# A change to a kernel

A Trainium2 kernel in raw Bass. Each change is traced through the code before it is run; then its result is given, and at the end why.

## The inputs

From the reference program:

~~~python
kernel_name = 'mk_decoder_postln_d1_seqx_r8_a095b8'
~~~

The reference program's inputs, by name, type and shape:

~~~text
x: float32 [4, 512, 128]
ctx_1024: float32 [4, 77, 128]
L0_attn_Wq: float32 [128, 128]
L0_attn_bq: float32 [128]
L0_attn_Wk: float32 [128, 128]
L0_attn_bk: float32 [128]
L0_attn_Wv: float32 [128, 128]
L0_attn_bv: float32 [128]
L0_attn_Wpos: float32 [128, 128]
L0_attn_Wf: float32 [128, 128]
L0_attn_bf: float32 [128]
L0_attn_u: float32 [16, 8]
L0_attn_v: float32 [16, 8]
L0_attn_gamma: float32 [128]
L0_attn_beta: float32 [128]
L0_xattn_wq: float32 [128, 128]
L0_xattn_wk: float32 [128, 128]
L0_xattn_wv: float32 [128, 128]
L0_xattn_wo: float32 [128, 128]
L0_xattn_bo: float32 [128]
L0_ffn_Wg: float32 [128, 8]
L0_ffn_bg: float32 [8]
L0_ffn_W1: float32 [8, 128, 512]
L0_ffn_b1: float32 [8, 512]
L0_ffn_W2: float32 [8, 512, 128]
L0_ffn_b2: float32 [8, 128]
~~~

## The kernel

This version passes the check below. Parts that the changes do not touch are left out, as marked.

~~~python
from contextlib import ExitStack
import numpy as np
import concourse.bass as bass
from concourse import mybir
F32 = mybir.dt.float32
F32R = mybir.dt.float32r
ALU = mybir.AluOpType
ACT = mybir.ActivationFunctionType
AX_X = mybir.AxisListType.X
P = 128
B, S, D = 4, 512, 128
H, HD = 16, 8
NT = B * S // P
QB = S // P
HG = 4
BAND = 32
M2 = 77
E = 8
HID = 4 * D
EPS = 1e-5
PASSES = (0, 0), (0, 1), (1, 0)
SCALE = float(D) ** -0.5
SCALE2 = float(HD) ** -0.5
ITS = B * HG
UNITS = 4 * QB
# ... lines 26 to 33 stand in the diff
def decoder_kernel(nc, t, out):
    with ExitStack() as ctx:
        def sb(name, shape, dt=F32):
            return ctx.enter_context(nc.sbuf_tensor(name, shape, dt))
        def sem(name):
            return ctx.enter_context(nc.semaphore(name))
        ident = sb("ident", [P, P])
        epsc = sb("epsc", [P, 1])
        attn = sb("attn", [P, NT, D])
        psum = ctx.enter_context(nc.psum_tensor("psum", [P, 8, 512], F32))
        xr = sb("xr", [P, NT, D])
        c = {"ctx": sb("c_ctx", [M2, B, D]), "wf": sb("c_wf", [P, D]), "bf": sb("c_bf", [P, D]),
             "bo": sb("c_bo", [P, D]), "wq2": sb("c_wq2", [P, HG, P]), "wk2": sb("c_wk2", [P, HG, P]),
             "wv2": sb("c_wv2", [P, D]), "wo2": sb("c_wo2", [P, D]), "negc": sb("c_negc", [P, 2])}
        c_loaded = sem("cross_inputs_loaded")
        self_attention(nc, t, ident, epsc, attn, psum, xr, c, c_loaded)
        with ExitStack() as late:
            def lsb(name, shape, dt=F32):
                return late.enter_context(nc.sbuf_tensor(name, shape, dt))
            x2T = lsb("x2T", [P, B * S])
            x2Th = lsb("x2Th", [P, B * S], F32R)
            x2Tl = lsb("x2Tl", [P, B * S], F32R)
            w = ExpertWeights(lsb, sem)
            cross_attention(nc, t, ident, epsc, attn, xr, c, x2T, x2Th, x2Tl, w, psum)
            experts(nc, t, ident, epsc, x2T, x2Th, x2Tl, w, psum, out)
# ... lines 59 to 66 stand in the diff
            return ctx.enter_context(nc.sbuf_tensor(name, shape, dt))
        def sem(name):
            return ctx.enter_context(nc.semaphore(name))
        padded = nc.dram_tensor("bd_rows", (3, 4, S * ROW), F32).ap()
        xnT = sb("xnT", [P, B * S])
        v_all = sb("v_all", [P, NT, D])
        wst = sb("wst", [P, HG, WST])
        bias = sb("bias", [P, HG, 3])
        biasm = sb("biasm", [P, HG, 3])
        lom = sb("lom", [P, 2])
        pos = sb("pos", [P, HG, S], F32R)
        staged = sb("staged", [P, 4, QB, ROW])
        with ExitStack() as ca:
            def sba(name, shape, dt=F32):
                return ca.enter_context(nc.sbuf_tensor(name, shape, dt))
            x = xr
            xh = sba("xh", [P, NT, D])
            st = sba("ln_st", [P, NT, 6])
            mv = sba("ln_mv", [P, NT, 2])
            rstd = sba("ln_rstd", [P, NT])
            gb = sba("gb", [P, 2])
            wv = sba("wv", [P, P])
            bvb = sba("bvb", [P, P])
            wposc = sba("wposc", [P, HG, P])
            peT = sba("peT", [P, S])
            posh = sba("posh", [P, HG, S], F32R)
            x_in = [sem(f"a_x_loaded{q}") for q in range(B)]
            id_in = sem("a_ident_loaded")
            pos_in = sem("a_positions_loaded")
            v_in = sem("a_values_loaded")
            w_in = sem("a_stack_weights_loaded")
            stat = sem("a_stats")
            sq = sem("a_sqrt")
            rs = sem("a_rstd")
            xhs = sem("a_xhat")
            tp = sem("a_transposed")
            xe = sem("a_xnT")
            vp = sem("a_v_psum")
            ve = sem("a_v")
            pp = sem("a_pos_psum")
            ph = sem("a_pos_high")
            pl = sem("a_pos_done")
            bs = sem("a_bias")
            epsm = sem("a_eps")
            warm = sem("a_warm")
            padz = sem("a_pad_zero")
            with nc.Block() as block:
                @block.sync
                def _(sp):
                    for q in (0, 2):
                        sp.dma_start(x[:, 4 * q:4 * q + 4, :],
                                     t["x"][q].rearrange("(p t) d -> p t d", t=QB)).then_inc(x_in[q], 16)
                    for dst, src in ((ident[:], t["ident"]), (gb[:], t["gb"])):
                        sp.dma_start(dst, src).then_inc(id_in, 16)
                    for dst, src in ((wv[:], t["wv"]), (bvb[:], t["bv"].to_broadcast([P, P]))):
                        sp.dma_start(dst, src).then_inc(v_in, 16)
                    sp.dma_start(wst[:], t["wst"].rearrange("g e r -> e g r")).then_inc(w_in, 16)
                @block.scalar
                def _(act):
# ... lines 126 to 128 left out
                    for dst, src in ((peT[:], t["peT"]), (wposc[:], t["wposC"].rearrange("g c r -> c g r")),
                                     (lom[:], t["lom"])):
                        act.dma_start(dst, src).then_inc(pos_in, 16)
# ... lines 132 to 135 left out
                    act.activation(rstd[:], mv[:, :, 1], ACT.Sqrt, bias=epsc[:, 0:1]).then_inc(sq, 1)
# ... lines 137 to 142 left out
                    for q in range(4):
                        act.wait_ge(tp, q + 1)
                        act.activation(xnT[:, q * S:(q + 1) * S].rearrange("e (p t) -> e t p", t=QB),
                                       psum[:, q, :].rearrange("e (t p) -> e t p", t=QB), ACT.Identity,
                                       bias=gb[:, 1:2], scale=gb[:, 0:1]).then_inc(xe, 1)
# ... lines 148 to 150 left out
                    pool.memset(staged[:, :, :, 0:1], 0.0).then_inc(padz, 1)
                    pool.wait_ge(padz, 1)
                @block.vector
                def _(v):
                    for i in range(NT):
                        if i % 4 == 0:
                            v.wait_ge(x_in[i // 4], 16)
                        v.bn_stats(st[:, i, :], x[:, i, :]).then_inc(rs, 1)
                    v.wait_ge(rs, NT)
                    for i in range(NT):
                        v.bn_aggr(mv[:, i, :], st[:, i, :]).then_inc(stat, 1)
                    v.wait_ge(sq, 1)
                    v.reciprocal(rstd[:], rstd[:]).then_inc(rs, 1)
                    v.wait_ge(rs, NT + 1)
                    for i in range(NT):
                        v.tensor_scalar(xh[:, i, :], x[:, i, :], mv[:, i, 0:1], rstd[:, i:i + 1],
                                        ALU.subtract, ALU.mult).then_inc(xhs, 1)
                    for g in range(HG):
                        v.wait_ge(ph, g + 1)
                        v.tensor_tensor(pos[:, g, :], psum[:, 4 + g, :], posh[:, g, :].bitcast(F32),
                                        ALU.subtract).then_inc(pl, 1)
                    v.wait_ge(w_in, 16)
                    v.tensor_tensor(bias[:, :, 0:1], wst[:, :, 2 * P:2 * P + 1], wst[:, :, 2 * P + 3:2 * P + 4],
                                    ALU.add).then_inc(bs, 1)
                    v.tensor_tensor(bias[:, :, 1:2], wst[:, :, 2 * P:2 * P + 1], wst[:, :, 2 * P + 2:2 * P + 3],
                                    ALU.add).then_inc(bs, 1)
                    v.tensor_copy(bias[:, :, 2:3], wst[:, :, 2 * P + 1:2 * P + 2]).then_inc(bs, 1)
                    v.wait_ge(bs, 3)
                    v.tensor_scalar(biasm[:, :, 0:2], bias[:, :, 0:2], lom[:, 0:1], None, ALU.mult).then_inc(bs, 1)
                    v.tensor_scalar(biasm[:, :, 2:3], bias[:, :, 2:3], lom[:, 1:2], None, ALU.mult).then_inc(bs, 1)
                    v.wait_ge(v_in, 32)
                    for q in range(4):
                        v.wait_ge(vp, q + 1)
                        v.tensor_tensor(v_all[:, 4 * q:4 * q + 4, :],
                                        psum[:, q + 4, :].rearrange("p (t d) -> p t d", t=4),
                                        bvb[:].rearrange("p (a d) -> p a d", a=1).to_broadcast([P, 4, D]),
                                        ALU.add).then_inc(ve, 1)
                @block.tensor
                def _(pe):
                    pe.wait_ge(pos_in, 16 * 3)
                    for g in range(HG):
                        pe.matmul(psum[:, 4 + g, :], wposc[:, g, :], peT[:], start=True, stop=True).then_inc(pp, 1)
                    pe.wait_ge(id_in, 32)
                    for q in range(4):
                        pe.wait_ge(xhs, 4 * q + 4)
                        for k in range(4):
                            last = pe.transpose(psum[:, q, k * P:(k + 1) * P], xh[:, 4 * q + k, :], ident[:])
                        last.then_inc(tp, 1)
                    pe.wait_ge(v_in, 32)
                    for q in range(4):
                        pe.wait_ge(xe, q + 1)
                        pe.wait_ge(pl, q + 1)
                        for k in range(4):
                            i = 4 * q + k
                            last = pe.matmul(psum[:, 4 + q, k * P:(k + 1) * P], xnT[:, i * P:(i + 1) * P],
                                             wv[:], start=True, stop=True)
                        last.then_inc(vp, 1)
        hi = sb("hi", [P, 2, S], F32R)
# ... lines 209 to 214 stand in the diff
        probT = sb("probT", [P, 2, 4, QB, P])
        vz = sb("vz", [P, 2, QB, 4, BAND])
        oT = sb("oT", [P, 2, P])
        rinv = sb("rinv", [P, 2, 4])
        minus = sb("minus_ident", [P, P], F32R)
        psA = [psum[:, k, :] for k in range(2)]
        psT = [psum[:, 2 + k, :] for k in range(2)]
        psD = psum[:, 4:6, :]
        psG = psum[:, 6, :]
        psO = psum[:, 7, :]
        s_proj = sem("s_projected")
        s_high = sem("s_high")
        s_stk = sem("s_stacked")
        s_d = sem("s_d_psum")
        s_row = sem("s_d_rows")
        s_row_early = sem("s_d_rows_early")
        w_land = [sem(f"s_rows_written{k}") for k in range(4)]
        r_land = [sem(f"s_bd_read{k}") for k in range(RING)]
        s_ac = sem("s_content")
        s_neg = sem("s_negated")
        s_sub = sem("s_shifted")
        s_tr = sem("s_turned")
        s_exp = sem("s_exp")
        s_pv = sem("s_pv")
        s_oT = sem("s_oT")
        s_trO = sem("s_trO")
        s_rinv = sem("s_rinv")
        s_norm = sem("s_norm")
        s_vz = sem("s_vz")
# ... lines 244 to 258 stand in the diff
        def rows(h):
            return padded[h // 4 % 3, h % 4, :].rearrange("(p c) -> p c", c=QB * ROW)
        def shifted(h):
            return padded[h // 4 % 3, h % 4, S:S + S * S].rearrange("(p c) -> p c", c=QB * S)
        with nc.Block() as block:
            @block.sync
            def _(sp):
                def write(h):
                    last = h // 2 * QB + QB - 1
                    if last < EARLY:
                        sp.wait_ge(s_row, last // 2 + 1)
                        sp.wait_ge(s_row_early, last // 2 + 1)
                    else:
                        sp.wait_ge(s_row, last + 1 - EARLY // 2)
                        if last - QB < EARLY:
                            sp.wait_ge(s_row_early, EARLY // 2)
                    sp.dma_start(rows(h), staged[:, h % 4, :, :].rearrange("p r j -> p (r j)")
                                 ).then_inc(w_land[h % 4], 16)
                for h in range(HEADS):
                    write(h)
                    if h == 7:
                        for dst, src in ((c["wf"][:], t["wf"]), (c["bf"][:], t["bf"].to_broadcast([P, D])),
                                         (c["bo"][:], t["bo"].to_broadcast([P, D])), (c["negc"][:], t["negc"]),
                                         (c["wq2"][:], t["wq2"].rearrange("g e r -> e g r")),
                                         (c["wk2"][:], t["wk2"].rearrange("g e r -> e g r")),
                                         (c["wv2"][:], t["wv2"]), (c["wo2"][:], t["wo2"]),
                                         (c["ctx"][:], t["ctx"].rearrange("b m d -> m b d"))):
                            sp.dma_start(dst, src).then_inc(c_loaded, 16)
            @block.gpsimd
            def _(pool):
                def values(it):
                    b, g = it // HG, it % HG
                    if it >= 2:
                        pool.wait_ge(s_pv, 4 * (it - 1))
                    for j in range(QB):
                        pool.tensor_copy(vz[:, it % 2, j, :, 0:HD],
                                         v_all[:, 4 * b + j, BAND * g:BAND * g + BAND]
                                         .rearrange("p (r d) -> p r d", r=4)).then_inc(s_vz, 1)
                def shift(n):
                    pool.wait_ge(s_neg, n + 1)
# ... lines 299 to 312 stand in the diff
                pool.tensor_tensor(xr[:], xr[:], c["bf"][:].rearrange("p (a d) -> p a d", a=1)
                                   .to_broadcast([P, NT, D]), ALU.add).then_inc(s_xbf, 1)
                pool.wait_ge(s_xbf, 1)
            @block.scalar
            def _(act):
                def high(m, kind, g, bank=psG):
                    col = 1 if kind == FOR_K else 0
                    act.wait_ge(s_proj, m + 1)
                    if m >= 2:
                        act.wait_ge(s_stk, m - 1)
                    act.activation(hi[:, m % 2, :], bank, ACT.Identity, bias=biasm[:, g, kind:kind + 1],
                                   scale=lom[:, col:col + 1]).then_inc(s_high, 1)
                def row_pair(n):
                    it, hp, r = pair_place(n)
                    act.wait_ge(s_d, n + 1)
                    if r == 0 and it:
                        act.wait_ge(w_land[2 * hp], 16 * it)
                        act.wait_ge(w_land[2 * hp + 1], 16 * it)
                    act.activation(staged[:, 2 * hp:2 * hp + 2, r, 1:ROW], psD, ACT.Copy).then_inc(s_row, 1)
                def exp(n):
                    blk = n // 4
                    act.wait_ge(s_tr, n + 1)
                    if n % QB == 0 and blk >= 2:
                        act.wait_ge(s_pv, blk - 1)
                    act.activation(probT[:, blk % 2, n % 4, :, :], psT[n % 2].rearrange("p (j i) -> p j i", j=QB),
                                   ACT.Exp, scale=-1.0).then_inc(s_exp, 1)
                def read(h):
                    act.wait_ge(w_land[h % 4], 16 * (h // 4 + 1))
                    if h >= RING:
                        act.wait_ge(s_neg, QB * (h - RING + 1))
                    act.dma_start(bd[:, h % RING, :, :].rearrange("p r j -> p (r j)"),
                                  shifted(h)).then_inc(r_land[h % RING], 16)
                for m, (kind, it, bank) in enumerate(FIRST_STACKS):
                    high(m, kind, it % HG, bank)
                    if m == 2:
                        row_pair(0)
                for n in range(2, EARLY, 2):
                    row_pair(n)
                for h in range(2):
                    read(h)
                for s in range(N + LAG):
                    it, k = s // UNITS, s % UNITS
                    if k % 2 == 0 and EARLY + s // 2 < N // 2:
                        row_pair(EARLY + s // 2)
                    if s in (0, 2):
                        read(s // 2 + 2)
                    if s > 2 and k % 8 in (0, 6):
                        h = 2 * ((s + 10) // 8) + (k % 8 == 0)
                        if h < HEADS:
                            read(h)
                    if it + 2 < ITS and k == 1:
# ... lines 364 to 380 stand in the diff
                    if r == 1 and it:
                        v.wait_ge(w_land[2 * hp], 16 * it)
                        v.wait_ge(w_land[2 * hp + 1], 16 * it)
                    v.tensor_copy(staged[:, 2 * hp:2 * hp + 2, r, 1:ROW], bank).then_inc(s_row_early, 1)
                def negate(n):
                    v.wait_ge(s_ac, n + 1)
                    h = n // QB
                    if n % QB == 0:
                        v.wait_ge(r_land[h % RING], 16 * (h // RING + 1))
                    if n >= NEGS:
                        v.wait_ge(s_tr, n - NEGS + 1)
                    v.tensor_tensor_reduce(neg[:, n % NEGS, :], psA[n % 2], bd[:, h % RING, n % QB, :], -SCALE,
                                           HUGE, ALU.add, ALU.min, nmax[:, n % NEGS:n % NEGS + 1]).then_inc(s_neg, 1)
                def out_T(blk):
                    v.wait_ge(s_pv, blk + 1)
                    v.tensor_copy(oT[:, blk % 2, :], psO[:, 0:P]).then_inc(s_oT, 1)
                def norm(blk):
                    it, k, h, r = place(QB * blk)
                    b, lane = it // HG, BAND * (it % HG) + HD * h
                    n = psO[:, P:2 * P].rearrange("p (r c) -> p r c", r=4)
                    v.wait_ge(s_trO, blk + 1)
                    v.reciprocal(rinv[:, blk % 2, :].rearrange("p (r a) -> p r a", a=1),
                                 n[:, :, HD:HD + 1]).then_inc(s_rinv, 1)
                    v.wait_ge(s_rinv, blk + 1)
                    v.tensor_tensor(attn[:, QB * b:QB * b + QB, lane:lane + HD], n[:, :, 0:HD],
                                    rinv[:, blk % 2, :].rearrange("p (r a) -> p r a", a=1)
                                    .to_broadcast([P, QB, HD]), ALU.mult).then_inc(s_norm, 1)
                for m, (kind, it, bank) in enumerate(FIRST_STACKS):
                    stack(m, kind, it, bank)
                for n in range(1, EARLY, 2):
                    row_pair(n, psum[:, 2:4, :])
                for s in range(N + 4 + LAG + 4):
                    it, k = s // UNITS, s % UNITS
                    if s < N:
                        negate(s)
                    if it + 2 < ITS and k == 2:
# ... lines 417 to 425 stand in the diff
                        norm((s - 10) // 4)
            @block.tensor
            def _(pe):
                def project(m, kind, it, bank=psG):
                    b, g = it // HG, it % HG
                    if m >= len(FIRST_STACKS):
                        pe.wait_ge(s_stk, m)
                    half = slice(P, 2 * P) if kind == FOR_K else slice(0, P)
                    pe.matmul(bank, wst[:, g, half], xnT[:, S * b:S * b + S], start=True,
                              stop=True).then_inc(s_proj, 1)
                def positions(n, bank=psD):
                    it, hp, r = pair_place(n)
                    if hp == 0 and r == 0:
                        pe.wait_ge(s_stk, 1 if it == 0 else 4 if it == 1 else stack_no(it - 2, FOR_BD) + 1)
                    if n < EARLY and n % 2 and n >= 3:
                        pe.wait_ge(s_row_early, (n - 1) // 2)
                    if n < EARLY and n % 2 == 0 and n:
                        pe.wait_ge(s_row, n // 2)
                    if n >= EARLY:
                        pe.wait_ge(s_row, n - EARLY // 2)
# ... lines 446 to 462 stand in the diff
                        pe.wait_ge(s_sub, n // 2 + 1)
                    else:
                        pe.wait_ge(s_neg, n + 1)
                        pe.wait_ge(neg_eye, 1)
                    if n >= 2:
                        pe.wait_ge(s_exp, n - 1)
                    for j in range(QB):
                        last = pe.matmul(psT[n % 2][:, j * P:(j + 1) * P], neg[:, n % NEGS, j * P:(j + 1) * P],
                                         ident[:], start=j == 0, stop=n % 2 == 1 and j == QB - 1, is_transpose=True)
                    if n % 2 == 0:
                        last = pe.matmul(psT[n % 2].rearrange("k (j q) -> k j q", j=QB),
                                         nmax[:, n % NEGS:n % NEGS + 1].to_broadcast([P, P]),
                                         minus[:].rearrange("k (a q) -> k a q", a=1).to_broadcast([P, QB, P]),
                                         start=False, stop=True)
                    last.then_inc(s_tr, 1)
                def weigh(blk):
                    it, k, h, r = place(QB * blk)
                    pe.wait_ge(s_exp, QB * blk + QB)
                    if blk:
                        pe.wait_ge(s_norm, blk)
                    if k == 0:
                        pe.wait_ge(zeroed, 2)
                        pe.wait_ge(s_vz, 4 * it + 4)
                    for j in range(QB):
                        for r in range(QB):
                            last = pe.matmul(psO[BAND * r:BAND * r + BAND, 0:P], vz[:, it % 2, j, h, :],
                                             probT[:, blk % 2, r, j, :], start=j == 0, stop=j == QB - 1)
                    last.then_inc(s_pv, 1)
                def turn_out(blk):
                    pe.wait_ge(s_oT, blk + 1)
                    pe.transpose(psO[:, P:2 * P], oT[:, blk % 2, :], ident[:]).then_inc(s_trO, 1)
                for m, (kind, it, bank) in enumerate(FIRST_STACKS):
                    project(m, kind, it, bank)
                for n in range(EARLY):
                    positions(n, psum[:, 2:4, :] if n % 2 else psD)
                for s in range(N + 4 + LAG + 4):
                    it, k = s // UNITS, s % UNITS
                    if k % 2 == 0 and EARLY + s // 2 < N // 2:
                        positions(EARLY + s // 2)
                    if s < N:
                        content(s)
                    if LAG <= s < N + LAG:
                        turn(s - LAG)
                    if it + 2 < ITS and k == 0:
# ... lines 507 to 515 stand in the diff
                        turn_out((s - 9) // 4)
CU = 2 * QB
CLEAD = 5
HH = H // 2
def cross_attention(nc, t, ident, epsc, attn, xr, c, x2T, x2Th, x2Tl, w, psum):
    with ExitStack() as ctx:
        def sb(name, shape, dt=F32):
            return ctx.enter_context(nc.sbuf_tensor(name, shape, dt))
        T = QB
        wide = sb("attT", [P, B, S])
        y = sb("y1", [P, NT, D])
        st = sb("st2", [P, NT, 6])
        mv = sb("mv2", [P, NT, 2])
        rstd = sb("rstd2", [P, NT])
        x1 = sb("x1", [P, NT, D])
        x1T = x2T[:].rearrange("p (b i) -> p b i", b=B)
        cT = sb("cT", [P, B, M2])
        q2f = sb("q2f", [P, 2, S])
        q2h = sb("q2h", [P, 2, S], F32R)
        q2s = sb("q2s", [P, B, HG, S], F32R)
        q2w = sb("q2w", [P, 2, HG, P], F32R)
        k2f = sb("k2f", [P, HG, B, M2])
        k2h = sb("k2h", [P, HG, B, M2], F32R)
        k2s = k2h
        k2z = sb("k2z", [P, HG, B, 4, M2], F32R)
        v2o = sb("v2o", [M2, B, H, HD + 1])
        v2z = sb("v2z", [M2, 2, H, BAND])
        pr = sb("pr2", [P, 4, HH, M2])
        mx = sb("mx2", [P, 2, HH])
        pT = sb("pT2", [M2, 2, HH, P])
        o2T = sb("o2T", [P, 2, HG, P])
        rin = sb("rin2", [P, 2, H])
        at2 = attn
        x2 = y
        names = ["zeroed", "attT_ps", "attT", "y_ps", "res", "st", "mv", "sq", "rstd", "x1", "x1bo", "x1T_ps",
                 "x1T", "cT_ps", "cT", "k_ps", "k_full", "k_high", "k_stack", "k_band", "v_ps", "v2", "q_ps", "q_full",
                 "q_high0", "q_high1", "q_stack", "q_tile", "v_tile", "score", "max", "sub", "exp", "turned", "pT", "pv", "oT", "oN_ps", "inv",
                 "at2", "at2T_ps", "at2T", "y2_ps", "res2", "st2", "mv2", "sq2", "rstd2", "x2", "x2T_ps", "x2T", "x2T_high",
                 "x2T_low"]
        s = {n: ctx.enter_context(nc.semaphore("c_" + n)) for n in names}
        def scores_of(u):
            return psum[:, 2 * (u % 2):2 * (u % 2) + 2, 0:4 * M2].rearrange("p g (r m) -> p g r m", r=4)
        bankO, bankN = 6, 7
        with nc.Block() as block:
            @block.sync
            def _(sp):
                w.load_consts(sp, t)
                for e in range(2):
                    w.load(sp, t, e, e)
            @block.gpsimd
            def _(pool):
                pool.memset(k2z[:].bitcast(F32), 0.0).then_inc(s["zeroed"], 1)
                pool.memset(v2z[:], 0.0).then_inc(s["zeroed"], 1)
                pool.memset(v2o[:, :, :, HD:HD + 1], 1.0).then_inc(s["zeroed"], 1)
                pool.wait_ge(s["zeroed"], 3)
                pool.wait_ge(s["k_stack"], 1)
                for r in range(4):
                    rows = slice(BAND * r, BAND * r + BAND)
                    pool.tensor_copy(k2z[rows, :, :, r, :].rearrange("p g b m -> p (g b) m"),
                                     k2s[rows].rearrange("p g b m -> p (g b) m")).then_inc(s["k_band"], 1)
                    pool.wait_ge(s["k_band"], r + 1)
                def bring_q(b, k):
                    pool.wait_ge(s["zeroed"], 3)
# ... lines 579 to 582 left out
                def bring_v(b, k):
                    pool.wait_ge(s["zeroed"], 3)
# ... lines 585 to 588 left out
                def residual(b):
                    pool.tensor_tensor(xr[:, T * b:T * b + T, :], x1[:, T * b:T * b + T, :],
                                       c["bo"][:].rearrange("p (a d) -> p a d", a=1).to_broadcast([P, T, D]),
                                       ALU.add).then_inc(s["x1bo"], 1)
# ... lines 593 to 612 left out
            def _(act):
# ... lines 614 to 620 left out
                for dst, done in ((k2f, s["k_full"]), (k2h, s["k_high"])):
                    act.activation(dst[:].rearrange("p g b m -> p g (b m)"), psum[:, 4:8, 0:B * M2],
                                   ACT.Copy).then_inc(done, 1)
                act.wait_ge(s["mv"], NT)
                act.activation(rstd[:], mv[:, :, 1], ACT.Sqrt, bias=epsc[:, 0:1]).then_inc(s["sq"], 1)
# ... lines 626 to 679 left out
                for b in range(B):
                    if b % 2 == 0:
                        part = slice(b * T, b * T + 2 * T)
                        act.wait_ge(s["mv2"], part.stop)
                        act.activation(rstd[:, part], mv[:, part, 1], ACT.Sqrt,
                                       bias=epsc[:, 0:1]).then_inc(s["sq2"], 1)
                    act.wait_ge(s["x2T_ps"], b + 1)
                    act.activation(x2T[:, S * b:S * b + S], psum[:, 4 + b, :], ACT.Copy).then_inc(s["x2T"], 1)
                    act.activation(x2Th[:, S * b:S * b + S], psum[:, 4 + b, :], ACT.Copy).then_inc(s["x2T_high"], 1)
            @block.vector
            def _(v):
                def residual_and_stats(batches, y_ps, res, stats, ready=None):
                    for b in batches:
# ... lines 693 to 695 left out
                        v.tensor_tensor(y[:, T * b:T * b + T, :], psum[:, b, :].rearrange("p (t d) -> p t d", t=T),
                                        xr[:, T * b:T * b + T, :], ALU.add).then_inc(res, 1)
# ... lines 698 to 704 left out
                def normalise(tiles, dst, sq, inv, done, n=1):
                    v.wait_ge(sq, n)
                    part = slice(tiles.start, tiles.stop)
                    v.reciprocal(rstd[:, part], rstd[:, part]).then_inc(inv, 1)
                    v.wait_ge(inv, n)
                    for i in tiles:
                        v.tensor_scalar(dst[:, i, :], y[:, i, :], mv[:, i, 0:1], rstd[:, i:i + 1],
                                        ALU.subtract, ALU.mult).then_inc(done, 1)
# ... lines 713 to 719 left out
                v.scalar_tensor_tensor(k2s[:].rearrange("p g b m -> p (g b m)"),
                                       k2h[:].rearrange("p g b m -> p (g b m)").bitcast(F32),
                                       c["negc"][:, 1:2], k2f[:].rearrange("p g b m -> p (g b m)"),
                                       ALU.mult, ALU.add).then_inc(s["k_stack"], 1)
                normalise(range(NT), x1, s["sq"], s["rstd"], s["x1"])
                for n in range(B * HG):
# ... lines 726 to 731 left out
                    v.scalar_tensor_tensor(q2s[:, n // HG, n % HG, :], q2h[:, n % 2, :].bitcast(F32),
                                           c["negc"][:, 0:1], q2f[:, n % 2, :], ALU.mult,
                                           ALU.add).then_inc(s["q_stack"], 1)
                def shift(b, u):
# ... lines 736 to 741 left out
                    v.tensor_tensor(pr[:, u % 4, :, :].rearrange("p (g r) m -> p g r m", g=2), scores_of(u),
                                    mx[:, u % 2, :].rearrange("p (g r a) -> p g r a", g=2, a=1)
                                    .to_broadcast([P, 2, 4, M2]), ALU.subtract).then_inc(s["sub"], 1)
# ... lines 745 to 782 left out
                for b in range(B):
                    v.wait_ge(s["x2T_high"], b + 1)
                    v.tensor_tensor(x2Tl[:, S * b:S * b + S], x2T[:, S * b:S * b + S],
                                    x2Th[:, S * b:S * b + S].bitcast(F32), ALU.subtract).then_inc(s["x2T_low"], 1)
            @block.tensor
            def _(pe):
                def turn(bank, src, b, done):
                    for k in range(T):
                        last = pe.transpose(psum[:, bank, k * P:(k + 1) * P], src[:, T * b + k, :], ident[:])
                    last.then_inc(done, 1)
                def times(bank, src, w, done):
                    for k in range(T):
                        last = pe.matmul(psum[:, bank, k * P:(k + 1) * P], src[:, k * P:(k + 1) * P], w,
# ... lines 796 to 852 left out
                def weigh(b, u):
# ... lines 854 to 859 left out
                    for a in range(2):
                        g = 2 * h + a
                        for r in range(4):
                            last = pe.matmul(psum[BAND * r:BAND * r + BAND, bankO, g * P:(g + 1) * P],
# ... lines 864 to 914 left out
class ExpertWeights:
    def __init__(self, sb, sem):
# ... lines 917 to 928 left out
        self.high, self.split_done, self.picked = sem("e_w_high"), sem("e_w_split"), sem("e_pick")
    def load_consts(self, sp, t):
        for dst, src in ((self.wg[:], t["wg"]), (self.bg[:], t["bg"].to_broadcast([P, E])),
                         (self.order[:], t["order"]), (self.b2[:], t["b2"]), (self.pick[:], t["pick"])):
            sp.dma_start(dst, src).then_inc(self.consts_in, 16)
# ... lines 934 to 940 left out
    def split(self, pool, e, par, turn, used=None):
# ... lines 942 to 947 left out
        pool.tensor_copy(self.w1h[:, par, :], self.w1[:, par, :]).then_inc(self.high, 1)
        pool.wait_ge(self.high, 2 * e + 1)
        pool.tensor_tensor(self.w1l[:, par, :], self.w1[:, par, :], self.w1h[:, par, :].bitcast(F32),
                           ALU.subtract).then_inc(self.split_done, 1)
        pool.tensor_copy(self.w2h[:, par, :, :], self.w2[:, par, :, :]).then_inc(self.high, 1)
        pool.wait_ge(self.high, 2 * e + 2)
        pool.tensor_tensor(self.w2l[:, par, :, :], self.w2[:, par, :, :], self.w2h[:, par, :, :].bitcast(F32),
                           ALU.subtract).then_inc(self.split_done, 1)
def experts(nc, t, ident, epsc, x2T, x2Th, x2Tl, w, psum, out):
    with ExitStack() as ctx:
        def sb(name, shape, dt=F32):
            return ctx.enter_context(nc.sbuf_tensor(name, shape, dt))
        def sem(name):
            return ctx.enter_context(nc.semaphore(name))
# ... lines 962 to 971 left out
        selS = sb("selS", [P, B * S], F32R)
        accT = x2T[:].rearrange("p (b i) -> p b i", b=B)
        part = sb("part", [P, 2, S])
        share = sb("share", [P, 2, S])
        hf = sb("hf", [P, C, S])
        hh = sb("hh", [P, 2, C, S], F32R)
        hl = sb("hl", [P, 2, C, S], F32R)
# ... lines 979 to 982 left out
        names = ["zeroed", "gate_step", "gate_exp", "sel_ps", "selS", "share_ps", "share", "hidden_ps", "gelu", "gelu_high", "gelu_low", "out_ps", "weighted",
# ... lines 984 to 988 left out
        with nc.Block() as block:
# ... lines 990 to 1002 left out
            def _(pool):
                pool.memset(selS[:].bitcast(F32), 0.0).then_inc(s["zeroed"], 1)
# ... lines 1005 to 1008 left out
            def _(act):
                act.wait_ge(s["gate_step"], 3)
                act.activation(pr[:], pr[:], ACT.Exp).then_inc(s["gate_exp"], 1)
                def hidden(p, k):
# ... lines 1013 to 1015 left out
                    for c in range(C):
# ... lines 1017 to 1020 left out
                        act.activation(hf[:, c, :], psum[:, c, :], ACT.Gelu_apprx_tanh,
                                       bias=w.b1[:, par, c:c + 1]).then_inc(s["gelu"], 1)
                        if c == 0 and (k >= 2 or not first(p)):
                            act.wait_ge(s["out_ps"], STEPS * p + k - 1)
                        act.activation(hh[:, k % 2, c, :], psum[:, c, :], ACT.Gelu_apprx_tanh,
                                       bias=w.b1[:, par, c:c + 1]).then_inc(s["gelu_high"], 1)
                hidden(0, 0)
                hidden(0, 1)
                act.wait_ge(s["zeroed"], 1)
                for b in range(B):
                    act.wait_ge(s["sel_ps"], b + 1)
                    act.activation(selS[0:2 * E, b * S:(b + 1) * S], psum[0:2 * E, SEL_BANK[b], :],
# ... lines 1033 to 1042 left out
                for part in (slice(0, NT - QB), slice(NT - QB, NT)):
                    act.wait_ge(s["mv"], part.stop)
                    act.activation(rstd[:, part], mv[:, part, 1], ACT.Sqrt, bias=epsc[:, 0:1]).then_inc(s["sq"], 1)
            @block.vector
            def _(v):
# ... lines 1048 to 1058 left out
                def low_chunk(p, k, c):
                    v.wait_ge(s["gelu_high"], C * (STEPS * p + k) + c + 1)
                    v.tensor_tensor(hl[:, k % 2, c, :], hf[:, c, :], hh[:, k % 2, c, :].bitcast(F32),
                                    ALU.subtract).then_inc(s["gelu_low"], 1)
# ... lines 1063 to 1067 left out
                link(v.tensor_tensor(pr[:], psum[:, 0, 0:NT * E].rearrange("p (t e) -> p t e", e=E),
                                     all_tiles(w.bg[:]), ALU.add))
                link(v.tensor_reduce(m[:], pr[:], AX_X, ALU.max))
                link(v.tensor_tensor(pr[:], pr[:], per_tile(m[:]), ALU.subtract))
# ... lines 1072 to 1074 left out
                link(v.tensor_tensor(selp[:, :, E:2 * E], sel[:], selh[:].bitcast(F32), ALU.subtract))
                def add(p, k):
# ... lines 1077 to 1079 left out
                    v.scalar_tensor_tensor(part[:, k % 2, :], psum[:, bankY + k % 2, :],
                                           w.b2[:, bass.ds(2 * p + k // B, 1)], share[:, k % 2, :],
                                           ALU.add, ALU.mult).then_inc(s["weighted"], 1)
                    v.wait_ge(s["weighted"], STEPS * p + k + 1)
                    v.tensor_tensor(accT[:, b, :], accT[:, b, :], part[:, k % 2, :], ALU.add).then_inc(s["acc"], 1)
# ... lines 1085 to 1087 left out
                def slot(p, k):
                    low(p, k)
                    if k:
                        bring(p, k - 1)
                        add(p, k - 1)
                    elif not first(p):
                        bring(p - 1, STEPS - 1)
                        add(p - 1, STEPS - 1)
# ... lines 1096 to 1112 left out
                def normalise(n, tiles):
# ... lines 1114 to 1116 left out
                    for i in range(tiles.start, tiles.stop):
                        v.tensor_scalar(fin[:, i, :], psum[:, i // QB, i % QB * P:(i % QB + 1) * P],
                                        mv[:, i, 0:1], rstd[:, i:i + 1], ALU.subtract,
                                        ALU.mult).then_inc(s["final"], 1)
                others, last = slice(0, NT - QB), slice(NT - QB, NT)
# ... lines 1122 to 1125 left out
                add(PAIRS - 1, STEPS - 1)
# ... lines 1127 to 1131 left out
            def _(pe):
                def hidden(p, k, c):
# ... lines 1134 to 1140 left out
                    for a, x in PASSES:
                        last = pe.matmul(psum[:, c, :], parts[0][a][:, par, c * P:(c + 1) * P],
                                         parts[1][x][:, b * S:(b + 1) * S], start=(a, x) == PASSES[0],
                                         stop=(a, x) == PASSES[-1])
                    last.then_inc(s["hidden_ps"], 1)
                def down(p, k, c):
# ... lines 1147 to 1153 left out
                    if c == C - 1:
                        if b == 0:
                            pe.wait_ge(w.picked, 2 * p + par + 1)
                        pe.matmul(weight[:, k % 2, :], w.pickw[:, par, :], selS[:, b * S:(b + 1) * S],
# ... lines 1158 to 1213 left out
def choose(v, link, gexp, pr, left, hit, sel, m, order, per_tile, all_tiles):
    v.wait_ge(gexp, 1)
    link(v.tensor_reduce(m[:], pr[:], AX_X, ALU.add))
# ... lines 1217 to 1219 left out
    for n in range(2):
# ... lines 1221 to 1225 left out
        link(v.scalar_tensor_tensor(left[:], hit[:], -2.0, left[:], ALU.mult, ALU.add))
    link(v.tensor_scalar(hit[:], left[:], 0.0, None, ALU.is_lt))
    link(v.tensor_tensor(sel[:], pr[:], hit[:], ALU.mult))
    link(v.tensor_reduce(m[:], sel[:], AX_X, ALU.add))
    link(v.tensor_scalar(m[:], m[:], 1e-8, None, ALU.add))
    link(v.reciprocal(m[:], m[:]))
    link(v.tensor_tensor(sel[:], sel[:], per_tile(m[:]), ALU.mult))
def in_bands(a):
    a = np.asarray(a)
    out = np.zeros(a.shape[:-1] + (HG, 4, BAND), a.dtype)
# ... lines 1236 to 1239 left out
def shape_constants():
# ... lines 1241 to 1244 left out
    j = np.arange(S)[None, :]
    peT = np.where(odd, np.cos(j * w), np.sin(j * w))
    row = np.arange(P)[:, None]
    in_band = row % BAND // HD
# ... lines 1249 to 1255 left out
def kernel(x, ctx_1024, L0_attn_Wq, L0_attn_bq, L0_attn_Wk, L0_attn_bk, L0_attn_Wv, L0_attn_bv, L0_attn_Wpos,
# ... lines 1257 to 1265 left out
    arrays = {
        "x": x, "ctx": ctx_1024, "wst": np.concatenate([wq, wk] + cols, axis=2),
        "wposC": posC,
        "gb": np.stack([A(L0_attn_gamma), A(L0_attn_beta)], axis=1),
# ... lines 1270 to 1278 left out
    for name, a in arrays.items():
        a = np.ascontiguousarray(a)
        feed[f"in_{name}"] = a
        t[name] = nc.dram_tensor(f"in_{name}", a.shape, mybir.dt.from_np(a.dtype), kind="ExternalInput").ap()
    out = nc.dram_tensor("out_0", (B, S, D), F32, kind="ExternalOutput").ap()
# ... lines 1284 to 1286 left out
~~~

## The check

Each version is built for the chip and then run in the instruction-level simulator with its race detector on. The run must end, and the outputs must be finite and agree with the reference within bounds. A version can fail by a data race, a semaphore race, a deadlock, NaN or inf, wrong values, a read of memory that it has not written, or a refusal by the build. The simulator fills memory that was never written with NaN and refuses most reads of bytes that still belong to an earlier tile.

## Change 1, to the kernel above

~~~diff
--- before.py
+++ after.py
@@ -26,8 +26,8 @@
 WST = 2 * P + 4
 LAG = 3
 ROW = S + 1
-RING = 6
-NEGS = 8
+RING = 5
+NEGS = 5
 HUGE = 3.4028234663852886e38
 def first(p):
     return isinstance(p, int) and p == 0
@@ -59,8 +59,6 @@
 def place(n):
     it, k = n // UNITS, n % UNITS
     return it, k, k // QB, k % QB
-def every(a, r):
-    return a.rearrange("e (p t) -> e t p", t=QB)[:, r, :]
 def self_attention(nc, t, ident, epsc, attn, psum, xr, c, c_loaded):
     with ExitStack() as ctx:
         def sb(name, shape, dt=F32):
@@ -209,6 +207,7 @@
         qvs = sb("qvs", [P, 2, S], F32R)
         qus = sb("qus", [P, 2, S], F32R)
         ks = sb("ks", [P, 2, S], F32R)
+        ksz = sb("ksz", [P, 2, 4, S], F32R)
         bd = sb("bd", [P, RING, QB, S])
         neg = sb("neg", [P, NEGS, S])
         nmax = sb("nmax", [P, NEGS], F32R)
@@ -244,15 +243,20 @@
         s_xbf = sem("s_xbf")
         zeroed = sem("s_zeroed")
         neg_eye = sem("s_minus_ident")
+        s_kz = sem("s_key_band")
+        kz_zero = sem("s_key_zero")
         N = ITS * UNITS
         HEADS = N // QB
         EARLY = 14
         FOR_BD, FOR_Q, FOR_K = 0, 1, 2
         def stack_of(kind, it):
-            return (qvs, qus, ks)[kind][:, it % 2, :]
+            dst = (qvs, qus, ks)[kind][:, it % 2, :]
+            return dst if kind == FOR_K else dst.rearrange("e (t p) -> e p t", t=QB)
+        def as_stack(kind, a):
+            return a if kind == FOR_K else a.rearrange("e (p t) -> e p t", t=QB)
         FIRST_STACKS = (FOR_BD, 0, psG), (FOR_Q, 0, psA[0]), (FOR_K, 0, psA[1]), (FOR_BD, 1, psO)
         def stack_no(it, kind):
-            return 4 + 3 * it + {FOR_BD: 0, FOR_Q: 1, FOR_K: 2}[kind] - (it == ITS - 2)
+            return 4 + 3 * it + {FOR_BD: 0, FOR_K: 1, FOR_Q: 2}[kind] - (it == ITS - 2)
         def pair_place(n):
             it, k = n // (UNITS // 2), n % (UNITS // 2)
             return it, k // QB, k % QB
@@ -299,14 +303,31 @@
                     pool.tensor_scalar(neg[:, n % NEGS, :], neg[:, n % NEGS, :],
                                        nmax[:, n % NEGS:n % NEGS + 1].bitcast(F32), None,
                                        ALU.subtract).then_inc(s_sub, 1)
+                def key_band(it, h):
+                    if h == 0:
+                        pool.wait_ge(s_stk, 3 if it == 0 else stack_no(it - 1, FOR_K) + 1)
+                        if it >= 2:
+                            pool.wait_ge(s_neg, UNITS * (it - 1))
+                    band = slice(BAND * h, BAND * h + BAND)
+                    pool.tensor_copy(ksz[band, it % 2, h, :], ks[band, it % 2, :]).then_inc(s_kz, 1)
+                    pool.wait_ge(s_kz, 4 * it + h + 1)
+                pool.memset(ksz[:].bitcast(F32), 0.0).then_inc(kz_zero, 1)
                 pool.tensor_scalar(minus[:], ident[:], -1.0, None, ALU.mult).then_inc(neg_eye, 1)
                 pool.memset(vz[:], 0.0).then_inc(zeroed, 1)
                 pool.wait_ge(zeroed, 1)
                 pool.memset(vz[:, :, :, :, HD:HD + 1], 1.0).then_inc(zeroed, 1)
+                pool.wait_ge(kz_zero, 1)
+                pool.wait_ge(neg_eye, 1)
+                pool.wait_ge(zeroed, 2)
+                for h in range(4):
+                    key_band(0, h)
                 values(0)
                 for n in range(N):
                     if n % 2:
                         shift(n)
+                    if n % UNITS in (7, 9, 11, 13) and n // UNITS + 1 < ITS:
+                        pool.wait_ge(s_sub, n // 2 + 1)
+                        key_band(n // UNITS + 1, (n % UNITS - 7) // 2)
                     if n % UNITS == 10 and n // UNITS + 1 < ITS:
                         values(n // UNITS + 1)
                 pool.wait_ge(c_loaded, 16 * 9)
@@ -364,17 +385,21 @@
                         high(stack_no(it, FOR_BD), FOR_BD, (it + 2) % HG)
                     if it + 1 < ITS:
                         if k == 5:
+                            high(stack_no(it, FOR_K), FOR_K, (it + 1) % HG)
+                        if k == 9:
                             high(stack_no(it, FOR_Q), FOR_Q, (it + 1) % HG)
-                        if k == 9:
-                            high(stack_no(it, FOR_K), FOR_K, (it + 1) % HG)
                     if s >= LAG:
                         exp(s - LAG)
             @block.vector
             def _(v):
                 def stack(m, kind, it, bank=psG):
                     v.wait_ge(s_high, m + 1)
-                    v.scalar_tensor_tensor(stack_of(kind, it), bank, bias[:, it % HG, kind:kind + 1],
-                                           hi[:, m % 2, :].bitcast(F32), ALU.add, ALU.subtract).then_inc(s_stk, 1)
+                    if kind == FOR_K and it >= 2:
+                        v.wait_ge(s_kz, 4 * it - 4)
+                    v.scalar_tensor_tensor(stack_of(kind, it), as_stack(kind, bank),
+                                           bias[:, it % HG, kind:kind + 1],
+                                           as_stack(kind, hi[:, m % 2, :].bitcast(F32)), ALU.add,
+                                           ALU.subtract).then_inc(s_stk, 1)
                 def row_pair(n, bank):
                     it, hp, r = pair_place(n)
                     v.wait_ge(s_d, n + 1)
@@ -417,9 +442,9 @@
                         stack(stack_no(it, FOR_BD), FOR_BD, it + 2)
                     if it + 1 < ITS:
                         if k == 6:
+                            stack(stack_no(it, FOR_K), FOR_K, it + 1)
+                        if k == 10:
                             stack(stack_no(it, FOR_Q), FOR_Q, it + 1)
-                        if k == 10:
-                            stack(stack_no(it, FOR_K), FOR_K, it + 1)
                     if s >= 8 and s % 4 == 0 and (s - 8) // 4 < HEADS:
                         out_T((s - 8) // 4)
                     if s >= 10 and s % 4 == 2 and (s - 10) // 4 < HEADS:
@@ -446,17 +471,18 @@
                     for a in range(2):
                         h = 2 * hp + a
                         band = slice(BAND * h, BAND * h + BAND)
-                        last = pe.matmul(bank[:, a, :], every(qvs[band, it % 2, :], r), pos[band, it % HG, :],
+                        last = pe.matmul(bank[:, a, :], qvs[band, it % 2, r * P:(r + 1) * P], pos[band, it % HG, :],
                                          start=True, stop=True)
                     last.then_inc(s_d, 1)
                 def content(n):
                     it, k, h, r = place(n)
-                    band = slice(BAND * h, BAND * h + BAND)
                     if k == 0:
-                        pe.wait_ge(s_stk, 3 if it == 0 else stack_no(it - 1, FOR_K) + 1)
+                        pe.wait_ge(s_stk, 2 if it == 0 else stack_no(it - 1, FOR_Q) + 1)
+                    if r == 0:
+                        pe.wait_ge(s_kz, 4 * it + h + 1)
                     if n >= 2:
                         pe.wait_ge(s_neg, n - 1)
-                    pe.matmul(psA[n % 2], every(qus[band, it % 2, :], r), ks[band, it % 2, :], start=True,
+                    pe.matmul(psA[n % 2], qus[:, it % 2, r * P:(r + 1) * P], ksz[:, it % 2, h, :], start=True,
                               stop=True).then_inc(s_ac, 1)
                 def turn(n):
                     if n % 2:
@@ -507,9 +533,9 @@
                         project(stack_no(it, FOR_BD), FOR_BD, it + 2)
                     if it + 1 < ITS:
                         if k == 4:
+                            project(stack_no(it, FOR_K), FOR_K, it + 1)
+                        if k == 8:
                             project(stack_no(it, FOR_Q), FOR_Q, it + 1)
-                        if k == 8:
-                            project(stack_no(it, FOR_K), FOR_K, it + 1)
                     if s >= 7 and s % 4 == 3 and (s - 7) // 4 < HEADS:
                         weigh((s - 7) // 4)
                     if s >= 9 and s % 4 == 1 and (s - 9) // 4 < HEADS:
~~~

### Trace

Step 1. The hunks, in order.
- Constants: `RING` 6→5 and `NEGS` 8→5. These touch `bd`, `r_land`, `neg`, `nmax`.
- `every` is deleted.
- `ksz` [P, 2, 4, S] F32R is added.
- Semaphores `s_kz` and `kz_zero` are added. `stack_of`/`as_stack` permute the BD and Q stacks. `stack_no` puts K before Q.
- Pool: `key_band`, a memset of `ksz`, three waits, and key bands at units 7, 9, 11, 13.
- Scalar: `high` for K at k=5 and for Q at k=9.
- Vector: `stack` gains a wait on `s_kz` and 3-D views. K moves to k=6 and Q to k=10.
- Tensor: `positions` and `content` take contiguous column slices. `content` contracts over all 128 partitions with `ksz` and has new waits.
- Tensor: `project` for K at k=4 and for Q at k=8.

Step 2. Space. Does `ksz` (2·4·512·4 = 16384 B) fit? Outer tensors are about 25612 B. The persistent self-attention tensors (`xnT`, `v_all`, `wst`, `pos`, `staged` and small ones) are about 61672 B. The second phase has `hi`, `qvs`, `qus`, `ks` 16384, `ksz` 16384, `bd` 40960, `neg` 10240, `probT` 16384, `vz` 4096, and about 1600 of small ones. The sum is near 193300 B. The Trainium skill's SBUF page gives about 208 KiB usable, so roughly 19 KiB remain.

Step 3. Layout. The old operand was position 4p+r, from "e (p t) -> e t p" at r. Now `as_stack` reads 4p+t and `stack_of` writes it to t·128+p. `positions` and `content` read `r * P:(r + 1) * P`, which is t=r with p running. That is the same set in the same order. PSUM, `hi` and destination views are all [128, 128, 4], partitions stay in dim 0, and `bias[:, it % HG, kind:kind + 1]` is still [P, 1]. K stays unpermuted on both sides. The scalar_tensor_tensor has one PSUM tensor input, as the PSUM page demands.

Step 4. Is the 128-row contraction equal to the band one? `ksz[:, slot, h, :]` holds `ks` on band h and zeros on the other three. `pool.memset(ksz[:].bitcast(F32), 0.0)` covers both slots and all h. `key_band` writes only partitions 32h..32h+31 of index h, so the zeros survive reuse. `qus` is written on all partitions by each Q stack, so the products outside the band are finite times zero. Values agree.

Step 5. Who orders the zeros before the copy and the copy before the matmul? Pool runs `pool.wait_ge(kz_zero, 1)` before `key_band(0, h)`, and each copy increments `s_kz`. `content` at r=0 waits `4 * it + h + 1`: 1, 2, 3, 4 for it=0, and 61..64 for it=15. Pool waits on each increment, so the counts are met by one increment each.

Step 6. Stack numbering. First stacks are m=0 BD0, 1 Q0, 2 K0, 3 BD1. For it=0 the loop gives BD2=4, K1=5, Q1=6. For it=13: 43, 44, 45. For it=14 there is no BD, so K15=4+42+1−1=46 and Q15=47. All three engines use k order 0/4/8, 1/5/9, 2/6/10, so the numbers match execution order.

Step 7. Did lowering the first content wait from 3 to 2 uncover `psA[1]`? K0 is projected into `psA[1]`, read by stack m=2, and content(1) overwrites it. content(0) also waits `s_kz`≥1, and `key_band(0, 0)` waited `s_stk`≥3 before that copy. The order runs through Pool. `psA[0]` is covered by `s_stk`≥2. `psO` with BD1 is covered by `positions(8)`, which waits 4.

Step 8. Reuse of `ks`. Stack K for it=2 overwrites slot 0, last read by key_band(0, 0..3); it waits `4 * it - 4` = 4. For it=15 it waits 56 = 4·13+4. Closed by `v.wait_ge(s_kz, 4 * it - 4)`.

Step 9. Reuse of `ksz`. key_band(2, 0) waits `s_neg`≥16, so negates 0..15 have finished, each after its content. Bands 1..3 follow on the same queue. `qus` for it=2 is overwritten at Vector s=26, after negate(26) waited `s_ac`≥27, which includes contents 0..15.

Step 10. `hi` and `psG`. `high(m)` waits `s_stk`≥m−1, so stack m−2 has left the same `hi` slot. `project(m)` waits `s_stk`≥m. Both are independent of kind.

Step 11. Can Pool stall the loop? At n=7 it waits `s_sub`≥4, its own shift(7). Then key_band(1, 0) waits `s_stk`≥6. Vector issues stack 5 at s=6, before negate(7), which shift(7) already needed. At n=23, `s_neg`≥16 is long met. content(16) needs `s_kz`≥5, done near n=7; content(28) needs 8, done near n=13. content(16) also waits `s_stk`≥7, given at s=10. For it=15 no further band is made, by `n // UNITS + 1 < ITS`. No cycle.

Step 12. `NEGS`=5. negate(n) waits `s_tr`≥n−4, thus turn(n−5), which Tensor issues at iteration n−2. That iteration needs negate(n−4) for content(n−2) and shift(n−5) or negate(n−5) for the turn. All precede negate(n). An odd turn waited `s_sub`, so the Pool use of the slot is finished too. Slot parity plays no part in `shift` or `turn`, which test n%2 and index n%5. `values` at n=26 waits `s_pv`≥4, from weigh(3) at Tensor s=19, earlier than any turn needing shift(27).

Step 13. `RING`=5. Reads: h=4 at s=6, h=5 at s=8, h=6 at s=14, h=7 at s=16. read(5) waits `s_neg`≥4, read(6) 8, read(7) 12: at most s−4. By then Scalar has done exp(s−4), whose turn needed negate(s−4), so the wait is already met. The last, h=63, falls at s=240 and waits 236. negate of head h waits `r_land[h % 5]` at 16·(h//5+1); the next increment of that semaphore comes from read(h+5), issued only after head h's four negates, so no increment is ambiguous. The overwritten bytes are read by then.

Step 14. DRAM slots repeat every 12 heads. Head h−12's read landed before its negate, and that reaches the later row write through `s_neg`, content, positions, `s_d` and `s_row`. The shorter ring leaves that chain intact.

Step 15. Operand rules. GpSimd touches `ks` and `ksz` in SBUF only, with matching start partitions. Matmul output stays 512 fp32 in one bank. Whether the builder accepts a zero bitcast memset in an F32R tensor the Trainium skill does not say; `k2z` is made the same way and it is no new form. `every` has no remaining printed use; left-out lines cannot be checked.

Step 16. Weighing. No step leaves an open fault. The riskiest new access is `content` reading `ksz` across Pool's zeroing and banding, closed by `pe.wait_ge(s_kz, 4 * it + h + 1)`, with slot reuse closed by `pool.wait_ge(s_neg, UNITS * (it - 1))`. The forecast is a pass.

Verdict before the run: it passes the check (chance of passing: 88 in 100).

### Result

The version passed the check. It also gave the right result on a Trainium2 chip.

## Why change 1 passed

A near version failed with a data race:

~~~text
RaceCondition: Serialization hazard (Pool instruction with Q7 core 2 writing SBUF partitions 32-47 then Pool instruction with Q7 core 0 writing SBUF partitions 32-47): the earlier instruction is Pool instruction #11 and engine Pool is only synchronized with Pool instructions through #10 when the current instruction issues; two Q7 cores both reading, or both writing, the same 16 SBUF partitions at the same time can corrupt data and hang the Pool engine (seen on trn2 hardware). Make the Pool engine wait for the earlier instruction's completion before it issues the current one.
Earlier instruction:
[cut]
~~~

From that version to this one:

~~~diff
--- before.py
+++ after.py
@@ -311,4 +311,5 @@
                     band = slice(BAND * h, BAND * h + BAND)
                     pool.tensor_copy(ksz[band, it % 2, h, :], ks[band, it % 2, :]).then_inc(s_kz, 1)
+                    pool.wait_ge(s_kz, 4 * it + h + 1)
                 pool.memset(ksz[:].bitcast(F32), 0.0).then_inc(kz_zero, 1)
                 pool.tensor_scalar(minus[:], ident[:], -1.0, None, ALU.mult).then_inc(neg_eye, 1)
@@ -317,4 +318,6 @@
                 pool.memset(vz[:, :, :, :, HD:HD + 1], 1.0).then_inc(zeroed, 1)
                 pool.wait_ge(kz_zero, 1)
+                pool.wait_ge(neg_eye, 1)
+                pool.wait_ge(zeroed, 2)
                 for h in range(4):
                     key_band(0, h)
@@ -324,4 +327,5 @@
                         shift(n)
                     if n % UNITS in (7, 9, 11, 13) and n // UNITS + 1 < ITS:
+                        pool.wait_ge(s_sub, n // 2 + 1)
                         key_band(n // UNITS + 1, (n % UNITS - 7) // 2)
                     if n % UNITS == 10 and n // UNITS + 1 < ITS:
~~~

The riskiest place is Pool's own instruction order. `key_band` writes partition bands starting at 32, 64 and 96, between instructions that start at partition 0. The message states the rule: two Q7 cores must not read, or write, the same 16 partitions at once, and Pool must wait for the earlier completion. Cores count from the operand's start partition, so partitions 32-47 belong to core 2 in a full-height instruction and to core 0 in `key_band(0, 1)`. The GPSIMD page adds that consecutive Pool instructions are no barrier between cores.

Ahead of the bands in this block, the near version waited for Pool's own work only through `zeroed` at 1 and `kz_zero` at 1. Instruction #11 is therefore likely `pool.memset(vz[:, :, :, :, HD:HD + 1], 1.0)`, racing with `key_band(0, 1)`; the message does not name the source lines. Here `pool.wait_ge(zeroed, 2)` orders that pair.

By the same rule, `pool.wait_ge(s_kz, 4 * it + h + 1)` separates each band copy from the next full-height instruction, such as `values(0)`. Likewise `pool.wait_ge(s_sub, n // 2 + 1)` separates `shift(9)`, `shift(11)` and `shift(13)` from the copies at 32, 64 and 96. The near run stopped at one pair, so those two lines' absence alone is not run.

The trace in hindsight. The pass was forecast without the deciding question: no step asks whether different Q7 cores meet on one 16-partition group. Step 5 comes closest, with "Pool waits on each increment", but reads those waits only as counts for the matmul. Step 11 treats the `s_sub` wait only as a possible stall, and `pool.wait_ge(zeroed, 2)` appears only unnamed, among step 1's "three waits". Step 16 ranks the cross-engine read of `ksz` as riskiest, while the near run failed inside Pool. The space total, stack numbers, ring waits and reuse counts recompute as written. The result settles step 15's doubt about the bitcast zero memset of an F32R tensor; its remark on `every` rested on left-out lines, and the build shows nothing needed the name.

To carry over. When a change adds Pool compute instructions starting at a partition other than 0, map cores to 16-partition groups from each operand's start, and check for a completion wait or an explicit drain between any two Pool instructions, neighbouring or not, that both read or both write shared partitions on which their maps differ.
